# A change to a kernel

A Trainium2 kernel in raw Bass. Each change is traced through the code before it is run; then its result is given, and at the end why.

## The inputs

From the reference program:

~~~python
kernel_name = 'mk_adj_ffn_d1_adj_r2_360ab9'
_drawn_inputs = setup_inputs
def setup_inputs(seed: int=0):
    np.random.seed(seed)
    _w = jnp.asarray
    def _rec_inputs():
        import jax
        import jax.numpy as jnp
        _gk = jax.random.key(seed)
        x = -0.0002928 + 1 * jax.random.normal(jax.random.fold_in(_gk, 1), (128, 128, 128), jnp.float32)
        _a = jax.random.bernoulli(jax.random.fold_in(_gk, 2), 0.125, (128, 128, 128))
        _a = jnp.logical_or(_a, jnp.swapaxes(_a, -1, -2))
        _a = jnp.logical_or(_a, jnp.eye(128, dtype=bool))
        _af = _a.astype(jnp.float32)
        _af = _af * jax.random.uniform(jax.random.fold_in(_gk, 3), (128, 128, 128), jnp.float32, 0.05, 1)
        adj = _af
        return (x, adj)
    x, adj = _rec_inputs()
    def _L0_gnn_setup():
        import jax, jax.numpy as jnp
        import numpy as np
        B, N, F_IN, F_OUT = (8, 1024, 128, 128)
        key = jax.random.key(seed)
        k1, k2, k3, k4 = jax.random.split(key, 4)
        node_features = jax.random.normal(k1, (B, N, F_IN), dtype=jnp.float32)
        adj_matrix = jax.random.uniform(k2, (B, N, N), dtype=jnp.float32)
        lim = 1.0 / np.sqrt(F_IN)
        W = jax.random.uniform(k3, (F_OUT, F_IN), minval=-lim, maxval=lim, dtype=jnp.float32)
        b = jax.random.uniform(k4, (F_OUT,), minval=-lim, maxval=lim, dtype=jnp.float32)
        return {'node_features': node_features, 'adj_matrix': adj_matrix, 'W': W, 'b': b}
    _L0_gnn_all = _L0_gnn_setup()
    _L0_gnn_in = {k: v for k, v in _L0_gnn_all.items() if k in ('W', 'b')}
    del _L0_gnn_all
    def _L0_ffn_setup():
        import jax, jax.numpy as jnp
        import numpy as np
        C = 128
        HID = 512
        E = 8
        TEMP = 1.0
        key = jax.random.key(seed)
        ks = jax.random.split(key, 7)
        x = jax.random.normal(ks[0], (8, 8192, C), dtype=jnp.float32)
        W1 = jax.random.normal(ks[1], (C, HID), dtype=jnp.float32) * 0.02
        b1 = jnp.zeros((HID,), dtype=jnp.float32)
        Wg = jax.random.normal(ks[2], (HID, E), dtype=jnp.float32) * 0.02
        bg = jnp.zeros((E,), dtype=jnp.float32)
        Wd = jax.random.normal(ks[3], (E, HID, C), dtype=jnp.float32) * 0.02
        bd = jnp.zeros((E, C), dtype=jnp.float32)
        return {'x': x, 'W1': W1, 'b1': b1, 'Wg': Wg, 'bg': bg, 'Wd': Wd, 'bd': bd}
    _L0_ffn_all = _L0_ffn_setup()
    _L0_ffn_in = {k: v for k, v in _L0_ffn_all.items() if k in ('W1', 'b1', 'Wg', 'bg', 'Wd', 'bd')}
    del _L0_ffn_all
    return {'x': x, 'adj': adj, 'L0_gnn_W': _L0_gnn_in['W'], 'L0_gnn_b': _L0_gnn_in['b'], 'L0_ffn_W1': _L0_ffn_in['W1'], 'L0_ffn_b1': _L0_ffn_in['b1'], 'L0_ffn_Wg': _L0_ffn_in['Wg'], 'L0_ffn_bg': _L0_ffn_in['bg'], 'L0_ffn_Wd': _L0_ffn_in['Wd'], 'L0_ffn_bd': _L0_ffn_in['bd']}
def setup_inputs(seed=0):
    import zlib
    import numpy as np
    out = dict(_drawn_inputs(seed))
    spreads = {'L0_ffn_b1': (0.0, 0.8), 'L0_ffn_bg': (0.0, 0.432), 'L0_ffn_bd': (0.0, 0.587)}
    factors = {'L0_ffn_W1': 5.062, 'L0_ffn_Wg': 4.886, 'L0_ffn_Wd': 6.693}
    for name, (base, spread) in spreads.items():
        noise = np.random.default_rng([zlib.crc32(name.encode()), seed]).standard_normal(out[name].shape)
        drawn = base * np.exp(spread * noise) if base else spread * noise
        out[name] = jnp.asarray(drawn.astype(out[name].dtype))
    for name, factor in factors.items():
        out[name] = (out[name] * factor).astype(out[name].dtype)
    return out
~~~

## The kernel

This version passes the check below. Parts that the changes do not touch are left out, as marked.

~~~python
from contextlib import ExitStack
import concourse.bass as bass
from concourse import mybir
ALU = mybir.AluOpType
ACT = mybir.ActivationFunctionType
AX_X = mybir.AxisListType.X
F32 = mybir.dt.float32
F32R = mybir.dt.float32r
BF16 = mybir.dt.bfloat16
I32 = mybir.dt.int32
P = 128
GRAPHS = 128
TOKENS = GRAPHS * P
D = 128
HID = 512
HC = HID // P
E = 8
T = 4
GROUPS = GRAPHS // T
GT = T * P
EPS = 1e-5
ROW = D + 3 + E
C_MEAN, C_RSTD, C_TOK, C_BELOW = D, D + 1, D + 2, D + 3
REGION = TOKENS + P
TILES = TOKENS // P + E
QUADS = TILES // T
DVE_TILES = 3
UA, UB = 6, 6
class Step:
    def __init__(self, unroll, k, c):
        self.n = unroll * k + c
        self.slot, self.slot2, self.slot3 = c % unroll, c % 2, c % 3
        self.nth = k + c // unroll
        self.fixed = isinstance(k, int)
def moe_gnn_kernel(nc, x, adj, gnn_w, gnn_b, w1, b1, wg, bg, wd, bd, out):
    with ExitStack() as ctx:
        def sb(name, shape, dt=F32):
            return ctx.enter_context(nc.sbuf_tensor(name, shape, dt))
        def bank(name, shape=(P, 512), dt=F32):
            return ctx.enter_context(nc.psum_tensor(name, list(shape), dt))
        def sem(name):
            return ctx.enter_context(nc.semaphore(name))
        table = nc.dram_tensor("table", [E * REGION + P, ROW], F32).ap()
        ident = sb("ident", [P, P])
        earlier = sb("earlier", [P, P], BF16)
        ones = sb("ones", [P, P], BF16)
        first_wins = sb("first_wins", [P, T, E])
        seed_tok = sb("seed_tok", [P, T], I32)
        group_tokens = sb("group_tokens", [P, T])
        minus_half = sb("minus_half", [P, 2 * T])
        pace = sb("pace", [1, 1])
        pace_out = sb("pace_out", [1, UB])
        gnn_w_sb = sb("gnn_w_sb", [P, D])
        gnn_wt = sb("gnn_wt", [P, D])
        gnn_b_row = sb("gnn_b_row", [1, D])
        gnn_b_rest = sb("gnn_b_rest", [1, 2, D])
        gnn_b_part = sb("gnn_b_part", [1, 3, T, D], BF16)
        gnn_b3 = sb("gnn_b3", [3, GT], BF16)
        w1_sb = sb("w1_sb", [P, HID])
        w1_hi = sb("w1_hi", [P, HID], F32R)
        w1_lo = sb("w1_lo", [P, HID], F32R)
        b1_col = sb("b1_col", [P, HC])
        wg_sb = sb("wg_sb", [P, HC, 32])
# ... lines 64 to 72 stand in the diff
        bn = sb("bn", [P, 2 * T, 6])
        m_sum = sb("m_sum", [P, 2 * T])
        m_diff = sb("m_diff", [P, 2 * T])
        m_sq = sb("m_sq", [P, 2 * T])
        m_between = sb("m_between", [P, 2 * T])
        m_within = sb("m_within", [P, 2 * T])
        mean1 = sb("mean1", [P, T])
        shift1 = sb("shift1", [P, T])
        deg = sb("deg", [P, 2, T])
        pow_in = sb("pow_in", [P, 3 * T])
        pow_out = sb("pow_out", [P, 2 * T])
        dinv = sb("dinv", [P, 2, T])
        xhat = sb("xhat", [P, T, D])
        xhat_t = sb("xhat_t", [P, GT])
        adj_t = sb("adj_t", [P, T, P])
        feats = sb("feats", [P, T, D])
        agg = sb("agg", [P, T, D])
        rows = sb("rows", [P, UA, T, ROW])
        x2hat = sb("x2hat", [P, T, D])
        x2hat_hi = sb("x2hat_hi", [P, 2, GT], F32R)
        x2hat_lo = sb("x2hat_lo", [P, 2, GT], F32R)
        hidden = sb("hidden", [P, 2, HC, GT])
        logits_t = sb("logits_t", [P, GT])
        logit = sb("logit", [P, T, E])
        top = sb("top", [P, T])
        cand = sb("cand", [P, T, E])
        best = sb("best", [P, T])
        chosen = sb("chosen", [P, T, E], BF16)
        base = sb("base", [P, E])
        place = sb("place", [P, T, E])
        place_own = sb("place_own", [P, T, E])
# ... lines 104 to 126 stand in the diff
        tanh_half = sb("tanh_half", [P, T, E])
        soft = sb("soft", [P, T, E])
        soft_r = sb("soft_r", [P, T, E])
        soft_sum = sb("soft_sum", [P, T])
        denom = sb("denom", [P, T])
        prob = sb("prob", [P, 2, T])
        yhat = sb("yhat", [P, T, D])
        yhat_hi = sb("yhat_hi", [P, 2, GT], F32R)
        yhat_lo = sb("yhat_lo", [P, 2, GT], F32R)
        result = sb("result", [P, UB, T, D])
        token = sb("token", [P, UB, T], I32)
        ps_x = bank("ps_x")
        ps_a = bank("ps_a")
        ps_f = bank("ps_f")
        ps_u = bank("ps_u")
        ps_h = [bank("ps_h0"), bank("ps_h1")]
        ps_g = bank("ps_g")
        ps_r = bank("ps_r")
        partial_ps = ps_r[:].rearrange("p (t c e) -> p t e c", t=T, c=HC)[:, :, 0:E]
        rank_ps = ps_r[:, 64:64 + (T + 1) * E].rearrange("p (t e) -> p t e", t=T + 1)
        ps_y = [ps_a, ps_f, ps_u, ps_g]
        gnn_in = sem("gnn_in")
        gnn_b_step = sem("gnn_b_step")
        gnn_b_in = sem("gnn_b_in")
        ffn_in = sem("ffn_in")
        experts_in = sem("experts_in")
        const_pool = sem("const_pool")
# ... lines 154 to 159 stand in the diff
        a_load = [sem(f"a_load{s}") for s in range(UA)]
        at_ps = sem("at_ps")
        at_sb = sem("at_sb")
        moment_step = sem("moment_step")
        stat = sem("stat")
        pow1 = sem("pow1")
        pow2 = sem("pow2")
        deg_ok = sem("deg_ok")
        dinv_ok = sem("dinv_ok")
        xhat_ok = sem("xhat_ok")
        xhat_act = sem("xhat_act")
        shift1_ok = sem("shift1_ok")
        xt_ps = sem("xt_ps")
        xt_sb = sem("xt_sb")
        f_ps = sem("f_ps")
        f_sb = sem("f_sb")
        u_ps = sem("u_ps")
        agg_ok = sem("agg_ok")
        x1_ok = sem("x1_ok")
        x2hat_ok = sem("x2hat_ok")
        x2t_ps = sem("x2t_ps")
# ... lines 181 to 192 left out
        numbered = sem("numbered")
        scattered = [sem(f"scattered{s}") for s in range(UA)]
        tab_step = sem("tab_step")
        tab_ok = sem("tab_ok")
        fill_ok = sem("fill_ok")
        fill_in = sem("fill_in")
        b_load = [sem(f"b_load{s}") for s in range(UB)]
# ... lines 200 to 210 left out
        res_ok = sem("res_ok")
        stored = [sem(f"stored{s}") for s in range(UB)]
        block = ctx.enter_context(nc.Block())
        def after(eng, s, n):
            if not (isinstance(n, int) and n <= 0):
                eng.wait_ge(s, n)
# ... lines 217 to 219 left out
        A_FIRST, A_LOOP, A_END = -1, 5, GROUPS - 3
        B_LOOP, B_END = 5, QUADS - 5
        assert (A_END - A_LOOP) % UA == 0 and (B_END - B_LOOP) % UB == 0
        def phase_a(eng, body):
            for c in range(A_FIRST, A_LOOP):
                body(0, c)
            with eng.Fori(0, (A_END - A_LOOP) // UA) as k:
                for j in range(UA):
                    body(k, A_LOOP + j)
            for c in range(A_END, GROUPS + 4):
                body(0, c)
        def phase_b(eng, body):
            for c in range(-1, B_LOOP):
                body(0, c)
            with eng.Fori(0, (B_END - B_LOOP) // UB) as k:
                for j in range(UB):
                    body(k, B_LOOP + j)
            for c in range(B_END, QUADS + 1):
                body(0, c)
        def group(k, c):
            if isinstance(k, int) and not 0 <= c < GROUPS:
                return None
            return Step(UA, k, c)
        def quad(k, c):
            if isinstance(k, int) and not 0 <= c < QUADS:
                return None
            return Step(UB, k, c)
        def fill(eng, experts):
            eng.wait_ge(fill_ok, 1)
# ... lines 249 to 254 stand in the diff
                after(sp, x1_ok, g.n - UA + 1)
                sp.dma_start(x_in[:, g.slot], x_view[bass.ds(g.n, 1)].rearrange("a p t f -> (a p) t f")
                             ).then_inc(x_load[g.slot], 16)
                after(sp, at_ps, g.n - UA + 1)
                sp.dma_start(adj_in[:, g.slot], adj_view[bass.ds(g.n, 1)].rearrange("a p t f -> (a p) t f")
# ... lines 260 to 289 stand in the diff
            pool.memset(bg_col[:], 0.0).then_inc(const_pool, 1)
            pool.memset(minus_half[:], -0.5)
            pool.memset(bn[:], 0.0)
            pool.memset(pow_in[:], 1.0)
            pool.memset(group_tokens[:], float(GT))
            pool.memset(pace[:], 0.0)
            pool.memset(ident[:], 0.0)
            pool.memset(earlier[:], 1.0)
            pool.memset(ones[:], 1.0)
            pool.memset(wg_sb[:], 0.0)
# ... lines 300 to 306 stand in the diff
            pool.wait_ge(const_pool, 2)
            pool.affine_select(out=ident[:], in_=ident[:], compare_op=ALU.not_equal, fill=1.0, base=0,
                               pattern=[[-1, P]], channel_multiplier=1)
            pool.affine_select(out=earlier[:], in_=earlier[:], compare_op=ALU.is_gt, fill=0.0, base=0,
# ... lines 311 to 318 stand in the diff
                after(pool, xhat_ok, g.n)
                pool.tensor_tensor(pow_out[:], pow_in[:, T:3 * T], minus_half[:], ALU.pow).then_inc(pow1, 1)
            def powers2(g):
                pool.wait_ge(stat, g.n + 3)
                pool.tensor_tensor(rows[:, g.slot, :, C_RSTD], pow_in[:, 0:T], minus_half[:, 0:T], ALU.pow
                                   ).then_inc(pow2, 1)
            def scatter(g):
                pool.wait_ge(row_ok, g.n + 1)
                after(pool, numbered, g.n)
                if not (g.fixed and g.n == GROUPS - 1):
                    pool.tensor_tensor(rows[:, (g.slot + 1) % UA, :, C_TOK], rows[:, g.slot, :, C_TOK],
                                       group_tokens[:], ALU.add).then_inc(numbered, 1)
                for t in range(T):
                    pool.indirect_dma_start(table, bass.IndirectOffsetOnAxis(ap=index[:, g.slot, t:t + 1], axis=0),
                                            rows[:, g.slot, t], None).then_inc(scattered[g.slot], 16)
            def body(k, c):
                if g := group(k, c + 1):
                    powers1(g)
                if g := group(k, c - 1):
# ... lines 338 to 343 stand in the diff
                pool.wait_ge(res_ok, T * (q.n + 1))
                after(pool, paced, q.n)
                pool.tensor_tensor(pace_out[:, q.slot:q.slot + 1], pace[:], pace[:], ALU.add).then_inc(paced, 1)
                for t in range(T):
                    pool.indirect_dma_start(
                        out_rows, bass.IndirectOffsetOnAxis(
                            ap=token[:, q.slot, t:t + 1], axis=0),
                        result[:, q.slot, t], None, bounds_check=last_token, oob_is_err=False,
                    ).then_inc(stored[q.slot], 16)
            def body(k, c):
                if q := quad(k, c - 1):
                    store(q)
            phase_b(pool, body)
            for s in range(UB):
                pool.wait_ge(stored[s], 16 * T * len(range(s, QUADS, UB)))
        @block.tensor
        def _(pe):
            pe.wait_ge(const_pool, 3)
            pe.wait_ge(gnn_in, 16 * 2)
            pe.transpose(ps_f[:, 0:P], gnn_w_sb[:], ident[:]).then_inc(wt_ps, 1)
# ... lines 364 to 371 left out
            def adj_transposes(g):
                pe.wait_ge(a_load[g.slot], 16 * (g.nth + 1))
                pe.wait_ge(xt_sb, g.n + 1)
                for t in range(T):
                    last = pe.transpose(ps_a[:, t * P:(t + 1) * P], adj_in[:, g.slot, t], ident[:])
                last.then_inc(at_ps, 1)
            def features(g):
                pe.wait_ge(xt_sb, g.n + 1)
                if g.fixed and g.n == 0:
                    pe.wait_ge(gnn_b_in, 16 * 3)
                after(pe, f_sb, g.n)
                pe.matmul(ps_f[:], ones[0:3, :], gnn_b3[:], start=True, stop=False, skip_group_check=True)
                for t in range(T):
                    last = pe.matmul(ps_f[:, t * D:(t + 1) * D], xhat_t[:, t * P:(t + 1) * P], gnn_wt[:],
                                     start=False, stop=(t == T - 1), skip_group_check=True)
                last.then_inc(f_ps, 1)
            def aggregate(g):
# ... lines 389 to 391 left out
                for t in range(T):
                    last = pe.matmul(ps_u[:, t * D:(t + 1) * D], adj_t[:, t], feats[:, t], start=True, stop=True)
# ... lines 394 to 400 left out
            def hidden_chunk(g, c):
# ... lines 402 to 406 left out
                after(pe, h_sb, HC * g.n + c - 1)
# ... lines 408 to 412 left out
            def gate(g):
                pe.wait_ge(h_sb, HC * (g.n + 1))
                if g.fixed and g.n == 0:
                    pe.wait_ge(const_pool, 4)
                after(pe, lt_sb, g.n)
                for c in range(HC):
                    last = pe.matmul(ps_g[32 * c:32 * c + 32], wg_sb[:, c], hidden[:, 0, c], start=True, stop=True)
# ... lines 420 to 426 left out
            def ranks(g):
                pe.wait_ge(chosen_ok, g.n + 1)
                pe.matmul(rank_ps[:, 0:T], earlier[:], chosen[:], start=True, stop=False, skip_group_check=True)
                for t in range(T):
                    n = T - t
                    last = pe.matmul(rank_ps[:, t + 1:T + 1], ones[:],
                                     chosen[:, t:t + 1].to_broadcast([P, n, E]), start=False, stop=(t == T - 1),
                                     skip_group_check=True)
                last.then_inc(rank_ok, 1)
            def body(k, c):
# ... lines 437 to 439 left out
                if cur:
                    adj_transposes(cur)
                if three:
                    gate(three)
                if cur:
                    features(cur)
                if three:
                    logits(three)
                if two:
                    hidden_chunk(two, 0)
                    hidden_chunk(two, 1)
                if cur:
                    aggregate(cur)
                if three:
                    ranks(three)
                if two:
                    hidden_chunk(two, 2)
                if nxt:
                    xhat_transposes(nxt)
                if two:
# ... lines 460 to 466 stand in the diff
                after(pe, ylo_sb, q.n)
                for t in range(T):
                    last = pe.transpose(ps_x[:, t * P:(t + 1) * P], yhat[:, t], ident[:])
                last.then_inc(yt_ps, 1)
            def hidden_b(q, c):
                if c == 0:
                    pe.wait_ge(yhi_sb, q.n + 1)
                    pe.wait_ge(ylo_sb, q.n + 1)
                after(pe, bh_sb, HC * q.n + c - 1)
                w = slice(c * P, (c + 1) * P)
                pe.matmul(ps_h[c % 2][:], w1_hi[:, w], yhat_hi[:, q.slot2], start=True, stop=False)
                pe.matmul(ps_h[c % 2][:], w1_hi[:, w], yhat_lo[:, q.slot2], start=False, stop=False)
# ... lines 479 to 485 stand in the diff
                after(pe, res_ok, T * (q.n - 1) + t + 1)
                pe.matmul(ps_y[t][:, 0:D], ones[0:3, :], bd3[:, bass.ds(col, D)], start=True, stop=False)
                for c in range(HC):
                    last = pe.matmul(ps_y[t][:, 0:D], hidden[:, q.slot2, c, t * P:(t + 1) * P],
                                     wd_sb[:, c, bass.ds(col, D)], start=False, stop=(c == HC - 1))
                last.then_inc(y_ps, 1)
            def body(k, c):
                prev, cur, nxt = quad(k, c - 1), quad(k, c), quad(k, c + 1)
                if cur:
                    hidden_b(cur, 0)
                if prev:
                    col0 = expert_column(prev, 0)
                if nxt:
                    yhat_transposes(nxt)
                if cur:
                    hidden_b(cur, 1)
                if prev:
                    col1 = expert_column(prev, 1)
                    expert(prev, 0, col0)
                    expert(prev, 1, col1)
                if cur:
                    hidden_b(cur, 2)
                if prev:
                    expert(prev, 2, expert_column(prev, 2))
                if cur:
                    hidden_b(cur, 3)
                if prev:
                    expert(prev, 3, expert_column(prev, 3))
            phase_b(pe, body)
        @block.scalar
        def _(act):
            act.dma_start(gnn_w_sb[:], gnn_w).then_inc(gnn_in, 16)
            act.dma_start(gnn_b_row[:], gnn_b.rearrange("(a f) -> a f", a=1)).then_inc(gnn_in, 16)
            act.dma_start(w1_sb[:], w1).then_inc(ffn_in, 16)
# ... lines 520 to 535 stand in the diff
                for t in range(DVE_TILES, T):
                    last = act.activation(xhat[:, t], x_in[:, g.slot, t], ACT.Identity, bias=shift1[:, t:t + 1],
                                          scale=pow_out[:, t:t + 1])
                last.then_inc(xhat_act, 1)
            def xhat_copy(g):
                act.wait_ge(xt_ps, g.n + 1)
                after(act, f_ps, g.n)
                act.copy(xhat_t[:], ps_a[:]).then_inc(xt_sb, 1)
            def adj_copy(g):
                act.wait_ge(at_ps, g.n + 1)
                after(act, u_ps, g.n)
                act.copy(adj_t[:].rearrange("p t m -> p (t m)"), ps_a[:]).then_inc(at_sb, 1)
            def feats_copy(g):
                act.wait_ge(f_ps, g.n + 1)
                act.wait_ge(dinv_ok, g.n + 1)
                after(act, u_ps, g.n)
                for t in range(T):
                    last = act.activation(feats[:, t], ps_f[:, t * D:(t + 1) * D], ACT.Copy,
                                          scale=dinv[:, g.slot2, t:t + 1])
                last.then_inc(f_sb, 1)
            def relu(g):
                act.wait_ge(u_ps, g.n + 1)
                after(act, x1_ok, g.n)
                for t in range(T):
                    last = act.activation(agg[:, t], ps_u[:, t * D:(t + 1) * D], ACT.Relu,
                                          scale=dinv[:, g.slot2, t:t + 1])
                last.then_inc(agg_ok, 1)
            def x2_copy(g):
                act.wait_ge(x2t_ps, g.n + 1)
                after(act, h_ps, HC * (g.n - 1))
                act.copy(x2hat_hi[:, g.slot2], ps_x[:]).then_inc(x2hi_sb, 1)
            def gelu(g, c):
                act.wait_ge(h_ps, HC * g.n + c + 1)
                if g.fixed and g.n == 0 and c == 0:
                    act.wait_ge(ffn_in, 16 * 4)
# ... lines 571 to 576 left out
            def body(k, c):
                nxt, cur, two, three = (group(k, c + d) for d in (1, 0, -2, -3))
                if two:
                    x2_copy(two)
                if cur:
                    adj_copy(cur)
                if three:
                    logits_copy(three)
                if cur:
                    feats_copy(cur)
                if two:
                    gelu(two, 0)
                    gelu(two, 1)
                if nxt:
                    normalize1(nxt)
                if cur:
                    relu(cur)
                if two:
                    gelu(two, 2)
                if nxt:
                    xhat_copy(nxt)
                if two:
# ... lines 599 to 604 stand in the diff
                act.copy(yhat_hi[:, q.slot2], ps_x[:]).then_inc(yhi_sb, 1)
            def gelu_b(q, c):
                act.wait_ge(bh_ps, HC * q.n + c + 1)
                after(act, y_ps, T * (q.n - 1))
                act.activation(hidden[:, q.slot2, c], ps_h[c % 2][:], ACT.Gelu, bias=b1_col[:, c:c + 1]
                               ).then_inc(bh_sb, 1)
            def tanh(q):
                act.wait_ge(b_load[q.slot], 16 * T * (q.nth + 1))
                after(act, prob_ok, q.n)
                act.activation(tanh_half[:], rows_b[:, q.slot, :, C_BELOW:C_BELOW + E], ACT.Tanh, scale=0.5
                               ).then_inc(tanh_ok, 1)
            def body(k, c):
                cur, nxt = quad(k, c), quad(k, c + 1)
                if cur:
                    gelu_b(cur, 0)
                if nxt:
                    yhat_copy(nxt)
                if cur:
                    tanh(cur)
                if cur:
                    gelu_b(cur, 1)
# ... lines 626 to 629 left out
        def _(dve):
            dve.wait_ge(const_pool, 2)
            dve.tensor_copy(rows[:, 0, :, C_TOK], seed_tok[:])
            dve.tensor_copy(tile_no[:], tile_no_i[:])
            dve.tensor_scalar(base[:], region_i[:], float(P), None, ALU.mult)
            dve.tensor_scalar(region0[:], region_i[:], float(P), None, ALU.mult).then_inc(v1_setup, 1)
            dve.wait_ge(v1_setup, 1)
            dve.tensor_scalar(filler[:, C_TOK:C_TOK + 1], base[:, 0:1], 0.0, float(TOKENS),
                              ALU.mult, ALU.add).then_inc(v1_setup, 1)
            dve.wait_ge(wt_ps, 1)
            dve.tensor_copy(gnn_wt[:], ps_f[:, 0:P]).then_inc(wt_sb, 1)
            dve.wait_ge(gnn_in, 16 * 2)
            rest = [gnn_b_row[:], gnn_b_rest[:, 0], gnn_b_rest[:, 1]]
            for part in range(3):
                if part:
                    dve.wait_ge(gnn_b_step, 2 * part)
                dve.tensor_copy(gnn_b_part[:, part], rest[part].rearrange("a (t f) -> a t f", t=1).to_broadcast(
                    [1, T, D])).then_inc(gnn_b_step, 1)
                if part < 2:
                    dve.wait_ge(gnn_b_step, 2 * part + 1)
                    dve.tensor_tensor(rest[part + 1], rest[part], gnn_b_part[:, part, 0], ALU.subtract
                                      ).then_inc(gnn_b_step, 1)
            def split_w1():
                dve.wait_ge(ffn_in, 16 * 4)
                dve.tensor_copy(w1_hi[:], w1_sb[:]).then_inc(const_dve, 1)
# ... lines 655 to 670 stand in the diff
                dve.tensor_tensor(x2hat_lo[:, g.slot2], ps_x[:], x2hat_hi[:, g.slot2].bitcast(F32), ALU.subtract
                                  ).then_inc(x2lo_sb, 1)
            def statistics(far, one, four, n):
                def x1_tile(t):
                    if one:
                        return dve.bn_stats(bn[:, t], rows[:, one.slot, t, 0:D])
                if far:
                    dve.wait_ge(x_load[far.slot], 16 * (far.nth + 1))
                    for t in range(T):
                        last = dve.bn_stats(bn[:, T + t], x_in[:, far.slot, t])
                if one:
                    dve.wait_ge(agg_ok, one.n + 1)
                    after(dve, scattered[one.slot], 16 * T * one.nth)
                    dve.tensor_tensor(rows[:, one.slot, :, 0:D], agg[:], x_in[:, one.slot], ALU.add).then_inc(x1_ok, 1)
                if four:
                    dve.wait_ge(rank_ok, four.n + 1)
                    dve.tensor_tensor(place[:], rank_ps[:, 0:T], base[:].rearrange("p (a e) -> p a e", a=1
                                      ).to_broadcast([P, T, E]), ALU.add).then_inc(place_step, 1)
                if one:
                    dve.wait_ge(x1_ok, one.n + 1)
                x1_tile(0)
                if four:
                    dve.wait_ge(place_step, 2 * four.n + 1)
                    dve.tensor_tensor(place_own[:], place[:], chosen[:], ALU.mult).then_inc(place_step, 1)
                    dve.tensor_tensor(base[:], base[:], rank_ps[:, T], ALU.add)
                x1_tile(1)
                if four:
                    dve.wait_ge(place_step, 2 * four.n + 2)
                    with nc.allow_low_precision("whole numbers below 2^24, seven of eight are zero"):
                        dve.tensor_reduce(index[:, four.slot], place_own[:], AX_X, ALU.add).then_inc(row_ok, 1)
# ... lines 701 to 713 left out
                dve.tensor_tensor(m_diff[:], even[:, :, 1], odd[:, :, 1], ALU.subtract)
                dve.tensor_tensor(m_sq[:], even[:, :, 2], odd[:, :, 2], ALU.add).then_inc(moment_step, 1)
                dve.wait_ge(moment_step, 3 * n + 2)
                dve.scalar_tensor_tensor(m_between[:], m_diff[:], 0.25, m_diff[:], ALU.mult, ALU.mult)
                dve.tensor_scalar(m_within[:], m_sq[:], 1.0 / D, EPS, ALU.mult, ALU.add).then_inc(moment_step, 1)
                if far:
                    dve.tensor_scalar(mean1[:], m_sum[:, T:2 * T], 0.5, None, ALU.mult)
                if one:
                    after(dve, pow2, one.n)
                    dve.tensor_scalar(rows[:, one.slot, :, C_MEAN], m_sum[:, 0:T], 0.5, None, ALU.mult)
                dve.wait_ge(moment_step, 3 * n + 3)
                dve.tensor_tensor(pow_in[:, 0:2 * T], m_within[:], m_between[:], ALU.add).then_inc(stat, 1)
            def normalize2(g, first, end):
                if first == 0:
                    dve.wait_ge(pow2, g.n + 1)
                    after(dve, x2t_ps, g.n)
                for t in range(first, end):
                    r = rows[:, g.slot, t]
                    last = dve.tensor_scalar(x2hat[:, t], r[:, 0:D], r[:, C_MEAN:C_MEAN + 1], r[:, C_RSTD:C_RSTD + 1],
                                             ALU.subtract, ALU.mult)
                if end == T:
                    last.then_inc(x2hat_ok, 1)
            def degrees(g):
                dve.wait_ge(a_load[g.slot], 16 * (g.nth + 1))
                after(dve, dinv_ok, g.n - 1)
                dve.tensor_reduce(deg[:, g.slot2], adj_in[:, g.slot], AX_X, ALU.add).then_inc(deg_ok, 1)
            def choose_and_normalize(three, nxt, one):
                def normalize_tile(t):
                    if nxt:
                        last = dve.tensor_scalar(xhat[:, t], x_in[:, nxt.slot, t], mean1[:, t:t + 1],
                                                 pow_out[:, t:t + 1], ALU.subtract, ALU.mult)
                        if t == DVE_TILES - 1:
                            last.then_inc(xhat_ok, 1)
                if three:
                    below = rows[:, three.slot, :, C_BELOW:C_BELOW + E]
# ... lines 749 to 752 left out
                if nxt:
                    dve.wait_ge(pow1, nxt.n + 1)
                    after(dve, agg_ok, nxt.n - 1)
                    dve.scalar_tensor_tensor(dinv[:, nxt.slot2], deg[:, nxt.slot2], 0.0, pow_out[:, T:2 * T], ALU.not_equal,
                                             ALU.mult).then_inc(dinv_ok, 1)
                    after(dve, xhat_act, nxt.n)
                    dve.scalar_tensor_tensor(shift1[:], mean1[:], -1.0, pow_out[:, 0:T], ALU.mult, ALU.mult
                                             ).then_inc(shift1_ok, 1)
                    after(dve, xt_ps, nxt.n)
                if three:
                    dve.wait_ge(choose_step, 5 * three.n + 2)
                    dve.tensor_tensor(below, logit[:], top[:].rearrange("p (t a) -> p t a", a=1).to_broadcast(
                        [P, T, E]), ALU.subtract).then_inc(choose_step, 1)
                normalize_tile(0)
                if three:
                    dve.wait_ge(choose_step, 5 * three.n + 3)
                    dve.scalar_tensor_tensor(cand[:], below, 0.0, first_wins[:], ALU.is_equal, ALU.mult
# ... lines 770 to 773 left out
                    dve.tensor_reduce(best[:], cand[:], AX_X, ALU.max).then_inc(choose_step, 1)
                for t in range(2, DVE_TILES):
                    normalize_tile(t)
                if one:
                    normalize2(one, 0, 1)
                if three:
                    dve.wait_ge(choose_step, 5 * three.n + 5)
                    after(dve, place_step, 2 * three.n)
                    dve.tensor_tensor(chosen[:], cand[:], best[:].rearrange("p (t a) -> p t a", a=1).to_broadcast(
                        [P, T, E]), ALU.is_equal).then_inc(chosen_ok, 1)
                if one:
                    normalize2(one, 1, T)
            def body(k, c):
                far, nxt, one, two, three, four = (group(k, c + d) for d in (2, 1, -1, -2, -3, -4))
                if isinstance(k, int) and c == A_FIRST:
                    degrees(nxt)
                statistics(nxt, one, four, Step(UA, k, c + 1).n)
                if two:
                    low2(two)
                if far:
                    degrees(far)
# ... lines 795 to 801 stand in the diff
            def link(ins):
                steps[0] += 1
                ins.then_inc(tab_step, 1)
# ... lines 805 to 823 stand in the diff
            link(dve.tensor_scalar(tile_row[:], tile_r2[:], float(E * REGION), None, ALU.min))
            link(dve.tensor_scalar(tile_col[:], tile_e[:], float(E - 1), float(D), ALU.min, ALU.mult))
            dve.engine_nop().then_inc(tab_ok, 1)
            def normalize_b(q):
                dve.wait_ge(b_load[q.slot], 16 * T * (q.nth + 1))
                after(dve, yt_ps, q.n)
                for t in range(T):
                    r = rows_b[:, q.slot, t]
                    last = dve.tensor_scalar(yhat[:, t], r[:, 0:D], r[:, C_MEAN:C_MEAN + 1], r[:, C_RSTD:C_RSTD + 1],
                                             ALU.subtract, ALU.mult)
                last.then_inc(yhat_ok, 1)
            def low_part(q):
                dve.wait_ge(yhi_sb, q.n + 1)
                dve.tensor_tensor(yhat_lo[:, q.slot2], ps_x[:], yhat_hi[:, q.slot2].bitcast(F32), ALU.subtract
                                  ).then_inc(ylo_sb, 1)
            def probability(q):
                dve.wait_ge(tanh_ok, q.n + 1)
                dve.tensor_scalar(soft[:], tanh_half[:], -1.0, 1.0, ALU.mult, ALU.add).then_inc(prob_step, 1)
                dve.wait_ge(prob_step, 4 * q.n + 1)
                dve.reciprocal(soft_r[:], soft[:]).then_inc(prob_step, 1)
# ... lines 844 to 846 left out
                dve.tensor_scalar(denom[:], soft_sum[:], 2.0, -float(E), ALU.mult, ALU.add).then_inc(prob_step, 1)
                dve.wait_ge(prob_step, 4 * q.n + 4)
                dve.reciprocal(prob[:, q.slot2], denom[:]).then_inc(prob_ok, 1)
            def results(q, t):
                dve.wait_ge(y_ps, T * q.n + t + 1)
                if t == 0:
                    dve.wait_ge(prob_ok, q.n + 1)
                    after(dve, stored[q.slot], 16 * T * q.nth)
                    dve.tensor_copy(token[:, q.slot], rows_b[:, q.slot, :, C_TOK])
                dve.scalar_tensor_tensor(result[:, q.slot, t], ps_y[t][:, 0:D], prob[:, q.slot2, t:t + 1],
                                         rows_b[:, q.slot, t, 0:D], ALU.mult, ALU.add).then_inc(res_ok, 1)
# ... lines 858 to 876 left out
def kernel(**inputs):
# ... lines 878 to 887 left out
    result = nc.dram_tensor("out_0_dram", (GRAPHS, P, D), F32, kind="ExternalOutput").ap()
# ... lines 889 to 891 left out
~~~

## The check

Each version is built for the chip and then run in the instruction-level simulator with its race detector on. The run must end, and the outputs must be finite and agree with the reference within bounds. A version can fail by a data race, a semaphore race, a deadlock, NaN or inf, wrong values, a read of memory that it has not written, or a refusal by the build. The simulator fills memory that was never written with NaN and refuses most reads of bytes that still belong to an earlier tile.

## Change 1, to the kernel above

~~~diff
--- before.py
+++ after.py
@@ -64,9 +64,9 @@
         wg_in = sb("wg_in", [P, HC, E])
         bg_col = sb("bg_col", [P, 1])
         wd_sb = sb("wd_sb", [P, HC, E * D])
-        bd_row = sb("bd_row", [1, E * D])
-        bd_rest = sb("bd_rest", [1, E * D])
-        bd_part = sb("bd_part", [1, 3, E * D], BF16)
+        bd_in_sb = sb("bd_in_sb", [P, E])
+        bd_rest = sb("bd_rest", [P, 2, E])
+        bd_part = sb("bd_part", [P, 3, E], BF16)
         bd3 = sb("bd3", [3, E * D], BF16)
         x_in = sb("x_in", [P, UA, T, D])
         adj_in = sb("adj_in", [P, UA, T, P])
@@ -104,23 +104,23 @@
         index = sb("index", [P, UA, T], I32)
         region_i = sb("region_i", [P, E], I32)
         region0 = sb("region0", [P, E])
-        count_f = sb("count_f", [1, E])
-        count_i = sb("count_i", [1, E], I32)
-        ntile_i = sb("ntile_i", [1, E], I32)
-        ntile_f = sb("ntile_f", [1, E])
-        upto = sb("upto", [1, E, E])
-        ntile_upto = sb("ntile_upto", [1, E, E])
-        last_tile = sb("last_tile", [1, E])
-        jump = sb("jump", [1, E])
-        tile_no_i = sb("tile_no_i", [1, TILES], I32)
-        tile_no = sb("tile_no", [1, TILES])
-        passed = sb("passed", [1, TILES, E])
-        jumped = sb("jumped", [1, TILES, E])
-        tile_e = sb("tile_e", [1, TILES])
-        tile_r = sb("tile_r", [1, TILES])
-        tile_r2 = sb("tile_r2", [1, TILES])
-        tile_col = sb("tile_col", [1, TILES], I32)
-        tile_row = sb("tile_row", [1, TILES], I32)
+        count_f = sb("count_f", [T, E])
+        count_i = sb("count_i", [T, E], I32)
+        ntile_i = sb("ntile_i", [T, E], I32)
+        ntile_f = sb("ntile_f", [T, E])
+        upto = sb("upto", [T, E, E])
+        ntile_upto = sb("ntile_upto", [T, E, E])
+        last_tile = sb("last_tile", [T, E])
+        jump = sb("jump", [T, E])
+        tile_no_i = sb("tile_no_i", [T, QUADS], I32)
+        tile_no = sb("tile_no", [T, QUADS])
+        passed = sb("passed", [T, QUADS, E])
+        jumped = sb("jumped", [T, QUADS, E])
+        tile_e = sb("tile_e", [T, QUADS])
+        tile_r = sb("tile_r", [T, QUADS])
+        tile_r2 = sb("tile_r2", [T, QUADS])
+        tile_col = sb("tile_col", [T, QUADS], I32)
+        tile_row = sb("tile_row", [T, QUADS], I32)
         fill_row = sb("fill_row", [1, E], I32)
         filler = sb("filler", [P, ROW])
         rows_b = sb("rows_b", [P, UB, T, ROW])
@@ -154,6 +154,8 @@
         const_dve = sem("const_dve")
         wt_ps = sem("wt_ps")
         wt_sb = sem("wt_sb")
+        bd_here = sem("bd_here")
+        bd_step = sem("bd_step")
         bd_in = sem("bd_in")
         v1_setup = sem("v1_setup")
         x_load = [sem(f"x_load{s}") for s in range(UA)]
@@ -249,6 +251,16 @@
             for e in experts:
                 r = eng.value_load(fill_row[0:1, e:e + 1], min_val=0, max_val=E * REGION - P)
                 eng.dma_start(table[bass.ds(r, P)], filler[:]).then_inc(fill_in, 16)
+        def table_written(eng):
+            eng.wait_ge(fill_in, 16 * (1 + E))
+            for s in range(UA):
+                eng.wait_ge(scattered[s], 16 * T * len(range(s, GROUPS, UA)))
+        def tile_start(eng, n, t):
+            return eng.value_load(tile_row[t:t + 1, bass.ds(n, 1)], min_val=0, max_val=E * REGION)
+        def load_tiles(eng, q, tiles):
+            for t in tiles:
+                r = tile_start(eng, q.n, t)
+                eng.dma_start(rows_b[:, q.slot, t], table[bass.ds(r, P)]).then_inc(b_load[q.slot], 16)
         @block.sync
         def _(sp):
             def load_group(g):
@@ -260,30 +272,37 @@
                              ).then_inc(a_load[g.slot], 16)
             load_group(Step(UA, 0, 0))
             load_group(Step(UA, 0, 1))
+            sp.wait_ge(gnn_b_step, 5)
+            for part in range(3):
+                sp.dma_start(gnn_b3[part:part + 1], gnn_b_part[:, part].rearrange("a t f -> a (t f)")
+                             ).then_inc(gnn_b_in, 16)
             def body(k, c):
                 if g := group(k, c + 3):
                     load_group(g)
+                if isinstance(k, int) and c == 1:
+                    sp.dma_start(bd_in_sb[:], bd.rearrange("e (q j) -> (e q) j", j=E)).then_inc(bd_here, 16)
+                    for h in range(HC):
+                        sp.dma_start(wd_sb[:, h].rearrange("p (e o) -> p e o", e=E),
+                                     wd[:, h * P:(h + 1) * P].rearrange("e p o -> p e o")).then_inc(experts_in, 16)
             phase_a(sp, body)
-            sp.wait_ge(v1_setup, 7)
+            sp.wait_ge(bd_step, 5)
             for part in range(3):
                 sp.dma_start(bd3[part:part + 1], bd_part[:, part]).then_inc(bd_in, 16)
             sp.dma_start(table[E * REGION:E * REGION + P], filler[:]).then_inc(fill_in, 16)
             fill(sp, range(E // 2))
-            sp.wait_ge(fill_in, 16 * (1 + E))
-            for s in range(UA):
-                sp.wait_ge(scattered[s], 16 * T * len(range(s, GROUPS, UA)))
             sp.wait_ge(tab_ok, 1)
-            def load_quad(q):
-                after(sp, res_ok, T * (q.n - UB + 1))
-                for t in range(T):
-                    r = sp.value_load(tile_row[0:1, bass.ds(T * q.n + t, 1)], min_val=0, max_val=E * REGION)
-                    sp.dma_start(rows_b[:, q.slot, t], table[bass.ds(r, P)]).then_inc(b_load[q.slot], 16)
-            for n in range(UB):
-                load_quad(Step(UB, 0, n))
+            first = [tile_start(sp, 0, t) for t in range(T // 2)]
+            table_written(sp)
+            for t in range(T // 2):
+                sp.dma_start(rows_b[:, 0, t], table[bass.ds(first[t], P)]).then_inc(b_load[0], 16)
+            load_tiles(sp, Step(UB, 0, 1), range(T // 2))
+            for n in range(2, UB):
+                load_tiles(sp, Step(UB, 0, n), range(T))
             def body(k, c):
                 q = quad(k, c + UB - 1)
                 if q and not (q.fixed and q.n < UB):
-                    load_quad(q)
+                    sp.wait_ge(res_ok, T * (q.n - UB + 1))
+                    load_tiles(sp, q, range(T))
             phase_b(sp, body)
         @block.gpsimd
         def _(pool):
@@ -300,7 +319,7 @@
             pool.memset(upto[:], 1.0)
             pool.memset(filler[:], 0.0)
             pool.iota(region_i[:], [[REGION // P, E]], base=0, channel_multiplier=0)
-            pool.iota(tile_no_i[:], [[1, TILES]], base=0, channel_multiplier=0)
+            pool.iota(tile_no_i[:], [[T, QUADS]], base=0, channel_multiplier=0)
             pool.iota(seed_tok[:], [[P, T]], base=0, channel_multiplier=1)
             pool.iota(first_wins[:], [[0, T], [-1, E]], base=E, channel_multiplier=0,
                       allow_small_or_imprecise_dtypes=True).then_inc(const_pool, 1)
@@ -311,8 +330,6 @@
                                pattern=[[1, P]], channel_multiplier=-1)
             pool.affine_select(out=upto[:], in_=upto[:], compare_op=ALU.is_ge, fill=0.0, base=0,
                                pattern=[[1, E], [-1, E]], channel_multiplier=0).then_inc(const_pool, 1)
-            pool.wait_ge(ffn_in, 16 * 4)
-            pool.tensor_copy(wg_sb[:, :, 0:E], wg_in[:]).then_inc(const_pool, 1)
             def powers1(g):
                 pool.wait_ge(stat, g.n + 1)
                 after(pool, xhat_act, g.n)
@@ -338,6 +355,9 @@
                     powers2(g)
                 if g := group(k, c - 4):
                     scatter(g)
+                if isinstance(k, int) and c == 0:
+                    pool.wait_ge(ffn_in, 16 * 4)
+                    pool.tensor_copy(wg_sb[:, :, 0:E], wg_in[:]).then_inc(const_pool, 1)
             phase_a(pool, body)
             last_token = pool.to_reg(TOKENS - 1)
             def store(q):
@@ -460,7 +480,7 @@
                     hidden_chunk(two, 3)
             phase_a(pe, body)
             pe.wait_ge(bd_in, 48)
-            pe.wait_ge(experts_in, 16 * (1 + HC))
+            pe.wait_ge(experts_in, 16 * HC)
             pe.wait_ge(tab_ok, 1)
             def yhat_transposes(q):
                 pe.wait_ge(yhat_ok, q.n + 1)
@@ -479,7 +499,7 @@
                 pe.matmul(ps_h[c % 2][:], w1_lo[:, w], yhat_hi[:, q.slot2], start=False, stop=True
                           ).then_inc(bh_ps, 1)
             def expert_column(q, t):
-                return pe.value_load(tile_col[0:1, bass.ds(T * q.n + t, 1)], min_val=0, max_val=(E - 1) * D)
+                return pe.value_load(tile_col[t:t + 1, bass.ds(q.n, 1)], min_val=0, max_val=(E - 1) * D)
             def expert(q, t, col):
                 if t == 0:
                     pe.wait_ge(bh_sb, HC * (q.n + 1))
@@ -520,16 +540,8 @@
             act.dma_start(b1_col[:], b1.rearrange("(c p) -> p c", p=P), allow_slow_non_contiguous=True
                           ).then_inc(ffn_in, 16)
             act.dma_start(wg_in[:], wg.rearrange("(c p) e -> p c e", p=P)).then_inc(ffn_in, 16)
-            act.wait_ge(gnn_b_step, 5)
-            for part in range(3):
-                act.dma_start(gnn_b3[part:part + 1], gnn_b_part[:, part].rearrange("a t f -> a (t f)")
-                              ).then_inc(gnn_b_in, 16)
             act.wait_ge(const_pool, 1)
             act.dma_start(bg_col[0:E], bg.rearrange("(e a) -> e a", a=1)).then_inc(ffn_in, 16)
-            act.dma_start(bd_row[:], bd.rearrange("(a e) c -> a (e c)", a=1)).then_inc(experts_in, 16)
-            for c in range(HC):
-                act.dma_start(wd_sb[:, c].rearrange("p (e o) -> p e o", e=E),
-                              wd[:, c * P:(c + 1) * P].rearrange("e p o -> p e o")).then_inc(experts_in, 16)
             def normalize1(g):
                 act.wait_ge(shift1_ok, g.n + 1)
                 after(act, xt_ps, g.n)
@@ -599,6 +611,12 @@
                     gelu(two, 3)
             phase_a(act, body)
             fill(act, range(E // 2, E))
+            act.wait_ge(tab_ok, 1)
+            first = [tile_start(act, 0, t) for t in range(T // 2, T)]
+            table_written(act)
+            for t in range(T // 2, T):
+                act.dma_start(rows_b[:, 0, t], table[bass.ds(first[t - T // 2], P)]).then_inc(b_load[0], 16)
+            load_tiles(act, Step(UB, 0, 1), range(T // 2, T))
             def yhat_copy(q):
                 act.wait_ge(yt_ps, q.n + 1)
                 after(act, bh_ps, HC * (q.n - 1))
@@ -655,16 +673,16 @@
                 dve.wait_ge(const_dve, 1)
                 dve.tensor_tensor(w1_lo[:], w1_sb[:], w1_hi[:].bitcast(F32), ALU.subtract).then_inc(const_dve, 1)
             def split_bd():
-                dve.wait_ge(experts_in, 16 * (1 + HC))
-                dve.tensor_copy(bd_part[:, 0], bd_row[:]).then_inc(v1_setup, 1)
-                dve.wait_ge(v1_setup, 3)
-                dve.tensor_tensor(bd_rest[:], bd_row[:], bd_part[:, 0], ALU.subtract).then_inc(v1_setup, 1)
-                dve.wait_ge(v1_setup, 4)
-                dve.tensor_copy(bd_part[:, 1], bd_rest[:]).then_inc(v1_setup, 1)
-                dve.wait_ge(v1_setup, 5)
-                dve.tensor_tensor(bd_row[:], bd_rest[:], bd_part[:, 1], ALU.subtract).then_inc(v1_setup, 1)
-                dve.wait_ge(v1_setup, 6)
-                dve.tensor_copy(bd_part[:, 2], bd_row[:]).then_inc(v1_setup, 1)
+                dve.wait_ge(bd_here, 16)
+                rest = [bd_in_sb[:], bd_rest[:, 0], bd_rest[:, 1]]
+                for part in range(3):
+                    if part:
+                        dve.wait_ge(bd_step, 2 * part)
+                    dve.tensor_copy(bd_part[:, part], rest[part]).then_inc(bd_step, 1)
+                    if part < 2:
+                        dve.wait_ge(bd_step, 2 * part + 1)
+                        dve.tensor_tensor(rest[part + 1], rest[part], bd_part[:, part], ALU.subtract
+                                          ).then_inc(bd_step, 1)
             def low2(g):
                 dve.wait_ge(x2hi_sb, g.n + 1)
                 after(dve, h_ps, HC * (g.n - 1))
@@ -795,7 +813,7 @@
                 choose_and_normalize(three, nxt, one)
                 if isinstance(k, int) and c == 0:
                     split_w1()
-                if isinstance(k, int) and c == GROUPS:
+                if isinstance(k, int) and c == 1:
                     split_bd()
             phase_a(dve, body)
             steps = [0]
@@ -805,19 +823,19 @@
                 dve.wait_ge(tab_step, steps[0])
             dve.wait_ge(row_ok, GROUPS)
             dve.tensor_copy(fill_row[:], base[0:1, :]).then_inc(fill_ok, 1)
-            link(dve.tensor_tensor(count_f[:], base[0:1, :], region0[0:1, :], ALU.subtract))
+            link(dve.tensor_tensor(count_f[:], base[0:T, :], region0[0:T, :], ALU.subtract))
             link(dve.tensor_scalar(count_i[:], count_f[:], float(P - 1), None, ALU.add))
             link(dve.tensor_scalar(ntile_i[:], count_i[:], P.bit_length() - 1, None, ALU.logical_shift_right))
             link(dve.tensor_copy(ntile_f[:], ntile_i[:]))
             link(dve.tensor_tensor(ntile_upto[:], upto[:], ntile_f[:].rearrange("p (a e) -> p a e", a=1).to_broadcast(
-                [1, E, E]), ALU.mult))
+                [T, E, E]), ALU.mult))
             link(dve.tensor_scalar(jump[:], ntile_f[:], -float(P), float(REGION), ALU.mult, ALU.add))
             link(dve.tensor_reduce(last_tile[:], ntile_upto[:], AX_X, ALU.add))
-            link(dve.tensor_tensor(passed[:], tile_no[:].rearrange("p (j a) -> p j a", a=1).to_broadcast([1, TILES, E]),
-                                   last_tile[:].rearrange("p (a e) -> p a e", a=1).to_broadcast([1, TILES, E]),
+            link(dve.tensor_tensor(passed[:], tile_no[:].rearrange("p (j a) -> p j a", a=1).to_broadcast([T, QUADS, E]),
+                                   last_tile[:].rearrange("p (a e) -> p a e", a=1).to_broadcast([T, QUADS, E]),
                                    ALU.is_ge))
             link(dve.tensor_tensor(jumped[:], passed[:], jump[:].rearrange("p (a e) -> p a e", a=1).to_broadcast(
-                [1, TILES, E]), ALU.mult))
+                [T, QUADS, E]), ALU.mult))
             link(dve.tensor_reduce(tile_e[:], passed[:], AX_X, ALU.add))
             link(dve.tensor_reduce(tile_r[:], jumped[:], AX_X, ALU.add))
             link(dve.scalar_tensor_tensor(tile_r2[:], tile_no[:], float(P), tile_r[:], ALU.mult, ALU.add))
~~~

### Trace

Step 1. The hunks, in order.
- Hunk 1: `bd_row` [1, 1024] becomes `bd_in_sb` [P, E]; `bd_rest` is [P, 2, E]; `bd_part` is [P, 3, E] BF16.
- Hunk 2: the tile-table buffers go from one partition to T = 4; the tile axis goes from TILES = 136 to QUADS = 34.
- Hunk 3: semaphores `bd_here`, `bd_step`.
- Hunk 4: helpers `table_written`, `tile_start` (reads `tile_row[t:t+1, n]`), `load_tiles`.
- Hunk 5 (sync): takes over the gnn_b3, bd and wd loads; the first quads' loads are restructured.
- Hunks 6 to 8 (pool): the `tile_no_i` iota pattern changes; the `wg_sb` copy moves to body c == 0.
- Hunks 9 and 10 (PE): `experts_in` count 16 * HC; `expert_column` reads `tile_col[t:t+1, q.n]`.
- Hunks 11 and 12 (ACT): loads removed; half the tiles of quads 0 and 1 are loaded here.
- Hunks 13 to 15 (DVE): `split_bd` rewritten and moved to c == 1; table arithmetic on T partitions.

Step 2. bd layout. `bd.rearrange("e (q j) -> (e q) j", j=E)` with bd [8, 128] gives q = 16 and shape [128, 8]. Partition 16e + q holds columns 8q..8q+7 of expert e. `bd_part[:, part]`, walked partition by partition, gives element 8(16e + q) + j = 128e + 8q + j, which is the order of a row of `bd3`, where expert e starts at 128e. Both sides have 1024 elements. The DMA's leading dim on the SBUF side is the partition, as the Trainium skill asks on its DMA page. The shapes [128, 8] and [1, 1024] differ in form; the Trainium skill does not say whether a builder accepts that, so a small doubt stays.

Step 3. split_bd counts. part 0: copy, `bd_step` 1; wait 1; subtract, 2. part 1: wait 2; copy, 3; wait 3; subtract, 4. part 2: wait 4; copy, 5. Sync waits for 5 after phase A. Each rest is written before it is read: `rest[1]` at 2, `rest[2]` at 4. `bd_here` reaches 16 from one DMA. The arithmetic order closes.

Step 4. Does DVE at c == 1 wait on something Sync issues too late? Sync's body(0, 1) first runs `load_group` for group 4; `after(sp, x1_ok, 4 - 6 + 1)` is non-positive and is skipped. Before that it waits for `gnn_b_step` 5, which DVE's set-up reaches after `wt_ps`. `wt_ps` needs `gnn_in` from ACT and const_pool 3 from Pool. Groups 0 and 1 are already loading. No cycle.

Step 5. `const_pool`: 1 after bg_col, 2 after the iotas, 3 after the selects, 4 after `wg_sb`. The copy sits after body c = 0 on Pool. Its own wait is `ffn_in` 64, whose fourth DMA waits only for const_pool 1. At c = 0 Pool has called powers1 for groups 0 and 1, both before `gate(0)`, which runs at PE's c = 3 and waits for 4. Pool's powers for later groups do not use its result, but they are queued behind it. Split_w1 also waits for `ffn_in`. Closed.

Step 6. Counts whose producers were removed. `experts_in` now has HC = 4 DMAs, 64, and PE waits for 64. `v1_setup` now ends at 2 and the printed `v1_setup` wait for 7 is gone. `bd_in` 48 has three DMAs. `gnn_b_in` 48 likewise.

Step 7. Loads of quads 0 and 1. SP issues t = 0, 1 and ACT t = 2, 3, each adding 16 to `b_load[0]`, and both for `b_load[1]`. Readers wait for 16 * T = 64, the full total, so partial completions cannot satisfy them. Both engines call `table_written`: `fill_in` 16 * 9 = 144 has one SP extra, four SP and four ACT DMAs; ACT issues its fill before waiting. Both read `tile_row` only after `tab_ok`. ACT's quad 1 loads follow its own `table_written`. Quads 2 to 5 are SP's. Quad 6 goes to slot 0 and waits `res_ok` 4, so quad 0's four results are done. No hang and no early read.

Step 8. Table arithmetic on four partitions. `base[0:T]` and `region0[0:T]` start at partition 0, as do all outputs. `base` is equal on all partitions, since the ones and region values do not vary; `rank_ps` column T comes from `ones` alone. `upto` is selected with `channel_multiplier=0`, so it is the same on each partition, as it should be. `last_tile` and `jump` are therefore equal on partitions 0 to 3. The only quantity that could differ between partitions is `tile_no`.

Step 9. Does partition t, column q hold tile number 4q + t? The readers need that: `tile_row[t:t + 1, bass.ds(n, 1)]` replaces index `T * q.n + t`. The writer is `pool.iota(tile_no_i[:], [[T, QUADS]], base=0, channel_multiplier=0)`. With base 0 and multiplier 0 the partition adds nothing; the value is 4q. The neighbouring `seed_tok` iota uses `channel_multiplier=1` where a partition term is wanted. By hand: q = 0 gives 0, 0, 0, 0 instead of 0, 1, 2, 3; q = 17 gives 68 four times; q = 33 gives 132 four times.

Step 10. Could a later line add t? DVE copies `tile_no_i` to `tile_no`; `passed` compares it with `last_tile`; `tile_r2` is `tile_no * P + tile_r`; then the min into `tile_row`. No printed line adds a partition term. So quad 0 loads table rows 0 to 127 four times. Expert columns agree with those rows, so each loaded tile computes correct results.

Step 11. Consequence. `store` scatters `result[:, slot, t]` to the rows named in `token[:, slot, t]`, for four copies of one tile. Tiles 4q + 1, 4q + 2 and 4q + 3 are never loaded, and every token has exactly one table row. About three quarters of the 16384 output rows are written by no DMA; `out_0_dram` is written by these scatters as far as printed. Never-written memory is NaN, so the output is not finite.

Step 12. Could something stop earlier? The four scatters of a quad now name the same output rows with no wait between them. The Trainium skill's DMA page states that DMAs on one queue are not ordered in their writes, so this is an overlap a detector could report if it resolves indirect addresses. Their data are equal, so values do not depend on it. Addresses remain in bounds through the min with E * REGION.

Step 13. Weighing. The missing partition term in `tile_no_i` is certain on every schedule. The first expected sign is NaN in the unwritten output rows; a race report on the duplicate scatters is the second possibility, and wrong finite values only if the output buffer starts zeroed. The bd shape doubt is small. The forecast is failure with NaN in the output.

Verdict before the run: it produces NaN or inf (chance of passing: 3 in 100).

### Result

The version failed with a data race.

~~~text
RaceCondition: Single-core race (core 0)
WRITE(out_0_dram) without proper synchronization with prior op WRITE(out_0_dram) that updates stored0 to 16, but this WRITE only waited on stored0 >= 0. Both are SDMA packets (numbered per (queue, engine) ring, over the whole run, in the order their producers registered them): prior is packet #128 on SWDGE queue 0 (qPoolDynamic) engine 0; current is packet #129 on SWDGE queue 0 (qPoolDynamic) engine 0: same ring (engine 0), but no packet from #128 up to (not including) #129 carries DMB or WB, and a bit on the later packet itself orders nothing before it. Remedy: DMB or WB on the earlier packet [cut]
Prior Instruction I-1606 :  PL DMACopy out=[dt.float32@out_0_dram_set:[[128, 16384], [1, 128]]] in=[dt.float32@result_set:[[3072, 128], [1, 128]], dt.int32@token_set:[[24, 128], [1, 1]], R[Pool_val_16383_1602]] queue=qPoolDynamic mode=Copy oob_is_err=False cce_op=AluOpType.bypass single_packet=False ant_dge_precooked=False  update:S[stored0]+=16
Current Instruction I-1607 :  PL DMACopy out=[dt.float32@out_0_dram_set:[[128, 16384], [1, 128]]] in=[dt.float32@result_set+128:[[3072, 128], [1, 128]], dt.int32@token_set+1:[[24, 128], [1, 1]], R[Pool_val_16383_1602]] queue=qPoolDynamic mode=Copy oob_is_err=False cce_op=AluOpType.bypass single_packet=False ant_dge_precooked=False  update:S[stored0]+=16
~~~

## Trying a fix

Step 9 found it: `tile_no_i` lacks the partition term. I-1606 and I-1607 scatter `result` tiles 0 and 1 of quad 0 into `out_0_dram`; as step 12 feared, both name the same rows, with `stored0` unwaited. The iota must supply 4q + t.

~~~diff
--- before.py
+++ after.py
@@ -320,5 +320,5 @@
             pool.memset(filler[:], 0.0)
             pool.iota(region_i[:], [[REGION // P, E]], base=0, channel_multiplier=0)
-            pool.iota(tile_no_i[:], [[T, QUADS]], base=0, channel_multiplier=0)
+            pool.iota(tile_no_i[:], [[T, QUADS]], base=0, channel_multiplier=1)
             pool.iota(seed_tok[:], [[P, T]], base=0, channel_multiplier=1)
             pool.iota(first_wins[:], [[0, T], [-1, E]], base=E, channel_multiplier=0,
~~~

Partition t, column q then holds 4q + t, so partitions 0 to 3 cover tiles 0 to 135 once each, ending at 4 * 33 + 3. The four scatters of a quad name different token rows, and every output row is written. No count or buffer size changes. The remaining risk is a fault hidden until now, such as the reshaping `bd` DMAs or a load shared by SP and ACT; the counts in the trace make that unlikely. Chance of passing: 91 in 100.

The patched version passed the check.

The pass confirms that one partition term removes the race, and that reshaped `bd` loads and the SP and ACT split of quads 0 and 1 pass with it; the patched version was not run on a chip. The patch cures the fault and gives up nothing of the change. "different token rows" holds for real tokens: filler rows share `TOKENS`, which is past `last_token`, so they are not stored.

## Why change 1 failed

The rule comes from the store loop: indirect DMAs issued with no wait between them are safe only while they name disjoint rows of the output. Disjoint tiles supply that, so every pair of partition and column must hold its own tile number.

Before the change the pattern `[[1, TILES]]` on one partition numbered all tiles, so no multiplier was needed.

A chip would be harmed as well. The overlapping writes carry equal data, but by the code three tiles in four are never loaded, so most output rows are never written (not run).

The trace in hindsight. Steps 9 to 11 found the real cause. The wrong step is 13, which ranked NaN in the output as "the first expected sign" and the race as "the second possibility".

Step 12 had the pair: "The four scatters of a quad now name the same output rows with no wait between them". It left open whether the detector "resolves indirect addresses" and went no further. The order of events was not weighed. NaN in rows that no DMA writes shows only when the finished output is looked at, while the duplicate stores meet at the first quad stored. The printed check runs "with its race detector on". The passing kernel did not settle it: its four scatters per quad, like those of the patched version, also have no wait between them. That rules out a detector that takes each scatter as a write of the whole output, but not one that leaves indirect writes unchecked.

Step 11 also speaks of "about three quarters"; of the 136 tiles 102 are never loaded, some of them possibly filler, so the share of the 16384 rows is only approximate.

To carry over. When a table indexed along one partition is spread over several, check that the iota feeding it, or a line after it, adds the right partition term. When the slip makes unordered indirect stores name the same rows, expect the race report before NaN in the unwritten rows.
